# A change to a kernel

A Trainium2 kernel in raw Bass. Each change is traced through the code before it is run; then its result is given, and at the end why.

## The inputs

From the reference program:

~~~python
kernel_name = 'mk_perceiver_d4_seqx_r4_52ba4f'
~~~

The reference program's inputs, by name, type and shape:

~~~text
x: float32 [16, 64, 256]
ctx_1024: float32 [16, 1601, 256]
mask_BxSxS2_bk1: bool [16, 64, 1601]
mask_1xSxS2_ff0: float32 [1, 64, 1601]
L0_attn_wq: float32 [256, 64]
L0_attn_bq: float32 [64]
L0_attn_wqc: float32 [64, 128]
L0_attn_bqc: float32 [128]
L0_attn_wqr: float32 [256, 128]
L0_attn_bqr: float32 [128]
L0_attn_wkv: float32 [256, 64]
L0_attn_bkv: float32 [64]
L0_attn_wkr: float32 [256, 128]
L0_attn_bkr: float32 [128]
L0_attn_wkc: float32 [64, 128]
L0_attn_bkc: float32 [128]
L0_attn_wv: float32 [64, 256]
L0_attn_bv: float32 [256]
L0_attn_wo: float32 [256, 256]
L0_attn_bo: float32 [256]
L0_ffn_Wg: float32 [8, 256]
L0_ffn_W1: float32 [8, 682, 256]
L0_ffn_W2: float32 [8, 682, 256]
L0_ffn_W3: float32 [8, 256, 682]
L1_xattn_Wq: float32 [256, 512]
L1_xattn_Wk: float32 [256, 512]
L1_xattn_Wv: float32 [256, 512]
L1_xattn_Wo: float32 [512, 256]
L1_xattn_bo: float32 [256]
L1_attn_w_qkv: float32 [768, 256]
L1_attn_b_qkv: float32 [768]
L1_attn_w_out: float32 [256, 256]
L1_attn_b_out: float32 [256]
L1_ffn_w1: float32 [1024, 256]
L1_ffn_conv_w: float32 [1024, 1, 3]
L1_ffn_conv_b: float32 [1024]
L1_ffn_w2: float32 [256, 1024]
L2_xattn_kernel_q: float32 [1, 1, 256, 256]
L2_xattn_kernel_k: float32 [1, 1, 256, 256]
L2_xattn_kernel_v: float32 [1, 1, 256, 256]
L2_xattn_bias_q: float32 [256]
L2_xattn_bias_k: float32 [256]
L2_xattn_bias_v: float32 [256]
L2_attn_Wq: float32 [256, 256]
L2_attn_Wk: float32 [256, 256]
L2_attn_Wv: float32 [256, 256]
L2_attn_Wfc: float32 [256, 256]
L2_attn_bfc: float32 [256]
L2_attn_gamma: float32 [256]
L2_attn_beta: float32 [256]
L2_ffn_wg_red: float32 [16, 256]
L2_ffn_wg: float32 [8, 16]
L2_ffn_w1: float32 [8, 256, 1024]
L2_ffn_b1: float32 [8, 1024]
L2_ffn_w2: float32 [8, 1024, 256]
L2_ffn_b2: float32 [8, 256]
L3_attn_cpe1_w: float32 [256, 1, 3]
L3_attn_cpe1_b: float32 [256]
L3_attn_norm1_g: float32 [256]
L3_attn_norm1_b: float32 [256]
L3_attn_in_w: float32 [256, 256]
L3_attn_in_b: float32 [256]
L3_attn_actp_w: float32 [256, 256]
L3_attn_actp_b: float32 [256]
L3_attn_dwc_w: float32 [256, 1, 3]
L3_attn_dwc_b: float32 [256]
L3_attn_qk_w: float32 [256, 512]
L3_attn_qk_b: float32 [512]
L3_attn_lepe_w: float32 [256, 1, 3]
L3_attn_lepe_b: float32 [256]
L3_attn_out_w: float32 [256, 256]
L3_attn_out_b: float32 [256]
L3_attn_cpe2_w: float32 [256, 1, 3]
L3_attn_cpe2_b: float32 [256]
L3_attn_norm2_g: float32 [256]
L3_attn_norm2_b: float32 [256]
L3_attn_fc1_w: float32 [256, 1024]
L3_attn_fc1_b: float32 [1024]
L3_attn_fc2_w: float32 [1024, 256]
L3_attn_fc2_b: float32 [256]
L3_ffn_router_w: float32 [8, 256]
L3_ffn_w1: float32 [8, 256, 1024]
L3_ffn_w2: float32 [8, 1024, 256]
~~~

## The kernel

This version passes the check below. Parts that the changes do not touch are left out, as marked.

~~~python
from contextlib import ExitStack
import numpy as np
import concourse.bass as bass
from concourse import mybir
F32 = mybir.dt.float32
U32 = mybir.dt.uint32
U8 = mybir.dt.uint8
BF16 = mybir.dt.bfloat16
ALU = mybir.AluOpType
ACT = mybir.ActivationFunctionType
AX = mybir.AxisListType
P = 128
B, S, D = 16, 64, 256
M = 1601
TOK = B * S
NT = TOK // P
DC = D // P
# ... lines 18 to 20 left out
BANK = 512
# ... lines 22 to 24 left out
E8 = 8
PAIRS = H16 // 2
PAIR_F = 2 * HD
NEG = -1.0e30
# ... lines 29 to 34 stand in the diff
    ("L0_bq", 1), ("L0_bkv", 1), ("L0_bqc", 1), ("L0_bkc", 1), ("L0_bqr", 1), ("L0_bkr", 1),
    ("L0_bqr_sw", 1), ("L0_bkr_sw", 1), ("L1a_bqk", 4), ("L1f_cw", 24), ("L1f_cb", 8),
# ... lines 37 to 47 left out
class Signal:
    def __init__(self, nc, ctx, name, credit=0):
        self.sem = ctx.enter_context(nc.semaphore(name))
        self.credit = credit
    def at(self, count):
        return count + self.credit
class Kit:
    pass
def give_credits(nc, signals):
    with nc.Block() as block:
        @block.sync
        def _(sp):
            for s in signals:
                if s.credit:
                    sp.sem_inc(s.sem, s.credit)
class Job:
    def __init__(self, groups, by, drain):
        self.groups, self.by, self.drain = groups, by, drain
def matmul_pass(nc, k, jobs, loaded=()):
# ... lines 67 to 69 left out
    for job in jobs:
        if job.by == "act":
            na += 1
            nth.append((k.act_drained, base_a + na))
        else:
            nv += 1
            nth.append((k.dve_drained, base_v + nv))
    with nc.Block() as block:
        @block.tensor
        def _(pe):
            for sem, value in loaded:
                pe.wait_ge(sem, value)
            for j, job in enumerate(jobs):
# ... lines 83 to 93 left out
                last.then_inc(k.filled, 1)
        @block.scalar
        def _(act):
            for j, job in enumerate(jobs):
                if job.by == "act":
                    act.wait_ge(k.filled, base_f + j + 1)
                    job.drain(act, k.ps[:, j % 8, :]).then_inc(k.act_drained, 1)
        @block.vector
        def _(dve):
            for j, job in enumerate(jobs):
                if job.by == "dve":
                    dve.wait_ge(k.filled, base_f + j + 1)
                    job.drain(dve, k.ps[:, j % 8, :]).then_inc(k.dve_drained, 1)
# ... lines 107 to 114 left out
        def _(sp):
            for dst, src in copies:
                sp.dma_start(dst, src).then_inc(k.weights, 16)
# ... lines 118 to 140 left out
        def _(act):
            act.wait_ge(k.ln_step, base + 2 * NT + 1)
            act.activation(k.rstd[:, 1, :], k.rstd[:, 0, :], ACT.Sqrt).then_inc(k.ln_root, 1)
# ... lines 144 to 160 left out
def add_transposed(nc, k, srcT, dst, add=True):
    jobs = []
    for t in range(NT):
        groups = [(lambda bank, c=c: bank[:, c * P:(c + 1) * P], [(srcT[:, c, t * P:(t + 1) * P], None)])
                  for c in range(DC)]
# ... lines 166 to 172 left out
def linear_jobs(wt, xT, kchunks, width, drain, by="act", krows=P):
# ... lines 174 to 182 left out
def residual_linear(nc, k, xT, w, kchunks, bias_row, dst, loaded=(), add=True):
    jobs = []
    for t in range(NT):
        products = [(xT[:, c, t * P:(t + 1) * P], w[:, c, :]) for c in range(kchunks)]
# ... lines 187 to 195 left out
def softmax_cross_attention(nc, k, name, ins, heads16, q_all):
    TPB = PAIRS if heads16 else 4
    U = 2 * TPB
    with ExitStack() as ctx:
        def sb(n, shape, dt=F32):
            return ctx.enter_context(nc.sbuf_tensor(f"{name}_{n}", shape, dt))
        def signal(n, credit=0):
            return Signal(nc, ctx, f"{name}_{n}", credit)
        rows_sb = sb("rows", [P, 2, KT, D])
# ... lines 205 to 218 left out
        loaded = [signal(f"loaded{j}") for j in range(2)]
# ... lines 220 to 225 left out
        t_filled = signal("t_filled", 8)
# ... lines 227 to 233 left out
        S_BANK, T_BANK, O_BANK = 0, 4, 6
        n_loads = 5 if heads16 else 3
# ... lines 236 to 431 left out
        def sb(n, shape, dt=F32):
            return ctx.enter_context(nc.sbuf_tensor(f"{name}_{n}", shape, dt))
        def signal(n, credit=0):
            return Signal(nc, ctx, f"{name}_{n}", credit)
        RPB = (KT + 1) // 2
        NR = 2 * RPB
        rows_sb = sb("rows", [P, 2, KT, D])
# ... lines 439 to 442 left out
        loaded = [signal(f"loaded{j}") for j in range(2)]
# ... lines 444 to 447 left out
        o_taken = signal("o_taken", 2)
# ... lines 449 to 508 left out
            def _(act):
                with act.Fori(0, B // 2) as i:
                    for r in range(NR):
                        act.wait_ge(s_filled.sem, i * (4 * NR) + 4 * (r + 1))
                        act.wait_ge(av_done.sem, i * NR + av_done.at(r - 1))
                        for x, t in enumerate(tiles_of(r)):
                            rows = key_rows(t)
                            act.activation(w_sb[0:rows, r % 2, x, :, :].rearrange("p g (r n) -> p r g n", n=P),
                                           k.ps[0:rows, 0:4, x * D:(x + 1) * D].rearrange(
                                               "p r (g n) -> p r g n", n=P), ACT.Silu).then_inc(s_taken.sem, 1)
# ... lines 519 to 533 left out
        last = dve.scalar_tensor_tensor(out[:, g * 8:(g + 1) * 8, :],
                                        xT[:, g:g + 1, bass.ds(at, S)].broadcast_to((P, 8, S)), scale,
                                        k.blocks8[:].unsqueeze(2).broadcast_to((P, 8, S)), ALU.mult, ALU.mult)
# ... lines 537 to 547 left out
        def sb(n, shape, dt=F32):
            return ctx.enter_context(nc.sbuf_tensor(f"{name}_{n}", shape, dt))
        def signal(n, credit=0):
            return Signal(nc, ctx, f"{name}_{n}", credit)
# ... lines 552 to 558 left out
        loaded = [signal(f"loaded{j}") for j in range(2)]
# ... lines 560 to 575 left out
            def _(sp):
                with sp.Fori(0, B // 2) as i:
                    for j in range(2):
                        sp.wait_ge(av_done.sem, i * 2 + av_done.at(j - 1))
                        sp.dma_start(ctxT[:, j, :, :], ins["ctxT"][i * 2 + j].rearrange("c p n -> p c n")
                                     ).then_inc(loaded[j].sem, 16)
            @block.gpsimd
            def _(pool):
                with pool.Fori(0, B // 2) as i:
                    for j in range(2):
                        pool.wait_ge(av_done.sem, i * 2 + av_done.at(j - 1))
                        pool.tensor_copy(q_sb[:, j, :, :], qT[:, :, bass.ds(i * P + j * S, S)]
                                         ).then_inc(q_ready.sem, 1)
# ... lines 589 to 680 left out
def self_attention(nc, k, name, qT, kT, v_all, attT, softmax, eps=0.0):
    with ExitStack() as ctx:
        def sb(n, shape, dt=F32):
            return ctx.enter_context(nc.sbuf_tensor(f"{name}_{n}", shape, dt))
        def signal(n, credit=0):
            return Signal(nc, ctx, f"{name}_{n}", credit)
# ... lines 687 to 702 left out
        t_filled = signal("t_filled")
# ... lines 704 to 706 left out
        done = signal("done", 1)
        step = signal("step")
        give_credits(nc, [wT_ready, av_done, taken, done])
        with nc.Block() as block:
            @block.gpsimd
            def _(pool):
                with pool.Fori(0, B // 2) as i:
                    for j in range(2):
                        pool.wait_ge(av_done.sem, i * 2 + av_done.at(j - 1))
                        pool.tensor_copy(kb[:, j, :, :], kT[:, :, bass.ds(i * P + j * S, S)]).then_inc(ready.sem, 1)
                        pool.tensor_copy(vb[:, j, :], v_all[:, i * 2 + j, :]).then_inc(ready.sem, 1)
# ... lines 718 to 765 left out
            def _(dve):
                with dve.Fori(0, B // 2) as i:
                    per_body = 8
                    count = [0]
                    def link(ins_):
                        count[0] += 1
                        ins_.then_inc(step.sem, 1)
                        dve.wait_ge(step.sem, i * per_body + count[0])
# ... lines 774 to 779 left out
                    if softmax:
# ... lines 781 to 789 left out
                        for j in range(2):
# ... lines 791 to 793 left out
                            dve.tensor_tensor(w[:, j, :, :], w[:, j, :, :], mxs[:, j, :].unsqueeze(2).broadcast_to(
                                (P, PAIRS, S)), ALU.mult).then_inc(w_ready.sem, 1)
# ... lines 796 to 806 left out
                    for j in range(2):
                        out = attT[:, :, bass.ds(i * P + j * S, S)]
                        dve.wait_ge(av_done.sem, i * 2 + av_done.at(j + 1))
                        dve.wait_ge(done.sem, i * 2 + done.at(j))
# ... lines 811 to 824 left out
                        if softmax:
                            dve.tensor_reduce(out, summed, AX.X, ALU.add).then_inc(done.sem, 1)
                        else:
                            dve.tensor_scalar(den[:], den[:], eps, None, ALU.add)
                            link(dve.tensor_reduce(num[:], summed, AX.X, ALU.add))
# ... lines 830 to 966 stand in the diff
        def _(dve):
            def link(ins_):
                k.n_dve_link += 1
                ins_.then_inc(k.dve_link, 1)
                dve.wait_ge(k.dve_link, k.n_dve_link)
            steps(dve, link)
def scalar_block(nc, k, steps):
    with nc.Block() as block:
        @block.scalar
        def _(act):
            def link(ins_):
                k.n_act_link += 1
                ins_.then_inc(k.act_link, 1)
                act.wait_ge(k.act_link, k.n_act_link)
            steps(act, link)
# ... lines 982 to 994 stand in the diff
            link(dve.max_index(idx[:, t, :], top[:, t, :], logits[:, t, :]))
        link(dve.tensor_copy(idxf[:], idx[:]))
        for r in range(2):
            link(dve.tensor_tensor(hot[:, :, r, :], k.iota8[:].unsqueeze(1).broadcast_to((P, NT, E8)),
                                   idxf[:, :, r:r + 1].broadcast_to((P, NT, E8)), ALU.is_equal))
# ... lines 1000 to 1016 stand in the diff
    matmul_pass(nc, k, [Job(groups, "dve", lambda e, bank: e.tensor_copy(
        logits[:].rearrange("p t e -> p (t e)"), bank[:, 0:NT * E8]))], [loaded])
def conv3(dve, link, out, src, w, bias, batches=B):
# ... lines 1020 to 1024 left out
class Stage:
    def __init__(self, nc, name):
        self.nc, self.name, self.ctx = nc, name, ExitStack()
# ... lines 1028 to 1032 left out
    def sb(self, n, shape, dt=F32):
        return self.ctx.enter_context(self.nc.sbuf_tensor(f"{self.name}_{n}", shape, dt))
# ... lines 1035 to 1040 left out
def stage_L0_attn(nc, k, ins):
    normed(nc, k)
    with Stage(nc, "L0a") as st:
# ... lines 1044 to 1052 left out
        loaded = load_block(nc, k, copies)
# ... lines 1054 to 1059 left out
        for n, bias in (("q", "L0_bq"), ("kv", "L0_bkv")):
            jobs += linear_jobs(w["w" + n], k.xnT, DC, 64, add_bias(k.col(bias), ACT.Gelu)(cT[n]))
        for n in "qk":
            for x, (suffix, table) in enumerate((("", k.rope_cos), ("_sw", k.rope_sin))):
                def drain(e, bank, m, n_, n=n, x=x, suffix=suffix, table=table):
# ... lines 1065 to 1068 left out
                jobs += linear_jobs(w[f"w{n}r{suffix}"], k.xnT, DC, 128, drain, by="dve")
# ... lines 1070 to 1077 left out
        for pair in range(B // 2):
            groups = [(lambda bank, h=h: bank[0:S, h * D:(h + 1) * D],
# ... lines 1080 to 1090 left out
def stage_L0_ffn(nc, k, ins):
    normed(nc, k)
    with Stage(nc, "L0f") as st:
# ... lines 1094 to 1103 stand in the diff
        INNER, HDIM = 512, 64
        IC = INNER // P
        q_ctx = st.sb("q_ctx", [P, B, 2, BANK])
        with Stage(nc, "L1q") as s2:
# ... lines 1108 to 1113 left out
            for h in range(8):
                r = HDIM * (h % 2)
                for f in range(DC):
                    for n in range(NHALF):
                        products = [(wkT[r:r + HDIM, h // 2, f * P:(f + 1) * P],
# ... lines 1119 to 1127 left out
        loaded = load_block(nc, k, [(wv[:], wk(ins["L1x_Wv"])), (wo[:], wk(ins["L1x_Wo"]))])
        accT = st.sb("accT", [P, DC, 8, TOK])
        oT = st.sb("oT", [P, IC, TOK])
        rows = q_ctx[:].rearrange("p b f n -> p b (f n)")
        jobs = []
        for b in range(B):
            for f in range(DC):
                groups = [(lambda bank, t=t: bank[:, t * P:(t + 1) * P],
# ... lines 1136 to 1156 left out
        loaded = load_block(nc, k, [(wqkv[:], wk(ins["L1a_wqkv"])), (wo[:], wk(ins["L1a_wo"]))])
# ... lines 1158 to 1161 left out
        bias = k.col("L1a_bqk")
# ... lines 1163 to 1186 left out
    def steps(dve, link):
        link(dve.tensor_reduce(amax[:], src[:], AX.X, ALU.max, apply_absolute_value=True))
        link(dve.tensor_scalar(amax[:], amax[:], 1e-5, None, ALU.max))
        link(dve.reciprocal(inv[:], amax[:]))
        link(dve.tensor_scalar(sc[:], inv[:], 127.0, None, ALU.mult))
        link(dve.reciprocal(inv[:], sc[:]))
        link(dve.tensor_tensor(src[:], src[:], sc[:].unsqueeze(2).broadcast_to((P, NT, width)), ALU.mult))
        round_clip(dve, link, src[:], -128.0, 127.0)
        link(dve.tensor_tensor(src[:], src[:], inv[:].unsqueeze(2).broadcast_to((P, NT, width)), ALU.mult))
    vector_block(nc, k, steps)
def quantise_weight(nc, k, st, name, w, chunks, width):
    part, mean, sc = (st.sb(name + n, [P, 1]) for n in ("part", "mean", "scale"))
# ... lines 1199 to 1203 left out
    def steps(dve, link):
        link(dve.reciprocal(sc[:], mean[:]))
        link(dve.tensor_scalar(w[:], w[:], sc[:, 0:1], None, ALU.mult))
        round_clip(dve, link, w[:], -1.0, 1.0)
    vector_block(nc, k, steps)
    return mean
def stage_L1_ffn(nc, k, ins):
    HID = 1024
    HC = HID // P
    layer_norm(nc, k, k.x, k.xn, 1e-5)
    with Stage(nc, "L1f") as st:
        w1, w2 = st.sb("w1", [P, DC, HID]), st.sb("w2", [P, HC, D])
        loaded = load_block(nc, k, [(w1[:], wk(ins["L1f_w1"])), (w2[:], wk(ins["L1f_w2"]))])
# ... lines 1217 to 1252 left out
        def _(dve):
            dve.wait_ge(*loaded)
# ... lines 1255 to 1260 left out
        loaded = load_block(nc, k, [
            (wq[:], wk(ins["L2x_wq"])), (wkk[:], wk(ins["L2x_wk"])), (wv[:], wk(ins["L2x_wv"])),
            (maskT[:, 0:KFULL, :], ins["maskT"][0:KFULL * P, :].rearrange("(t p) q -> p t q", p=P)),
            (maskT[0:KREST, KFULL, :], ins["maskT"][KFULL * P:M, :])])
        matmul_pass(nc, k, linear_jobs(wq, k.xnT, DC, D, add_bias(k.col("L2x_bq"), ACT.Relu)(qT)), [loaded])
        relu_cross_attention(nc, k, "L2c", ins, wkk, wv, qT, maskT, loaded)
def stage_L2_attn(nc, k, ins):
    normed(nc, k)
    with Stage(nc, "L2a") as st:
        w = {n: st.sb(n, [P, DC, D]) for n in ("wq", "wk", "wv", "wfc")}
        loaded = load_block(nc, k, [(w[n][:], wk(ins["L2a_" + n])) for n in w])
# ... lines 1272 to 1282 left out
        for t in range(NT):
            products = [(qT[:, c, t * P:(t + 1) * P], kT[:, c, t * P:(t + 1) * P]) for c in range(DC)]
# ... lines 1285 to 1287 left out
        def shift(dve, link):
# ... lines 1289 to 1298 left out
        for n in range(2):
            groups = [(lambda bank, t=t: bank[:, t * P:(t + 1) * P], [(s[:, 4 * n + t, :], None)]) for t in range(4)]
# ... lines 1301 to 1309 left out
        to_features(nc, k, k.xn, k.xnT, scale=k.col("L2a_gamma"), bias=k.col("L2a_beta"))
        residual_linear(nc, k, k.xnT, w["wfc"], DC, "L2a_bfc", k.x)
def stage_L2_ffn(nc, k, ins):
    normed(nc, k)
    with Stage(nc, "L2f") as st:
        GD = 16
        redT, wg = st.sb("redT", [P, DC, GD]), st.sb("wg", [E8, GD])
        wgT = st.sb("wgT", [GD, E8])
        loaded = load_block(nc, k, [(redT[:], wk(ins["L2f_redT"])), (wg[:], ins["L2f_wg"])])
        sq, norm = st.sb("sq", [E8, GD]), st.sb("norm", [E8, 1])
# ... lines 1320 to 1327 stand in the diff
            link(dve.tensor_reduce(norm[:], sq[:], AX.X, ALU.add))
        vector_block(nc, k, squares)
# ... lines 1330 to 1342 left out
        groups = [(lambda bank, t=t: bank[:, t * E8:(t + 1) * E8], [(xr[:, t * P:(t + 1) * P], wgT[:])])
# ... lines 1344 to 1346 left out
        def pick(dve, link):
# ... lines 1348 to 1350 left out
            link(dve.tensor_copy(idxf[:], idx[:]))
            link(dve.tensor_tensor(ex[:], logits[:], top[:, :, 0:1].broadcast_to((P, NT, E8)), ALU.subtract))
# ... lines 1353 to 1366 stand in the diff
        attT = st.sb("attT", [P, DC, TOK])
        silu_cross_attention(nc, k, "L3c", ins, attT)
        add_transposed(nc, k, attT, k.x)
def stage_L3_attn(nc, k, ins):
    normed(nc, k)
    HID = 1024
    with Stage(nc, "L3a") as st:
# ... lines 1374 to 1376 left out
        loaded = load_block(nc, k, [(w[n][:], wk(ins["L3a_" + n])) for n in w])
# ... lines 1378 to 1389 left out
        add_transposed(nc, k, u, tok, add=False)
        layer_norm(nc, k, tok, tok, 1e-5)
        to_features(nc, k, tok, k.xnT, scale=k.col("L3_n1g"), bias=k.col("L3_n1b"))
# ... lines 1393 to 1402 left out
        with Stage(nc, "L3q") as s2:
# ... lines 1404 to 1454 left out
            for c in range(DC):
                for n in range(NHALF):
                    groups = [(lambda bank, b=b: bank[:, b * S:(b + 1) * S],
# ... lines 1458 to 1480 left out
        add_transposed(nc, k, u, tok, add=False)
        vector_block(nc, k, lambda dve, link: link(dve.tensor_tensor(k.x[:], k.x[:], tok[:], ALU.add)))
        layer_norm(nc, k, tok, tok, 1e-5)
        to_features(nc, k, tok, k.xnT, scale=k.col("L3_n2g"), bias=k.col("L3_n2b"))
# ... lines 1485 to 1487 left out
CAPACITY = int(1.25 * TOK / E8 * 2)
def stage_L3_ffn(nc, k, ins):
    normed(nc, k)
    with Stage(nc, "L3f") as st:
# ... lines 1492 to 1516 stand in the diff
    p = np.arange(P)
# ... lines 1518 to 1523 left out
    t["causal_rows"] = np.where(np.arange(S)[None] > p[:, None] % S, NEG, 0.0)
# ... lines 1525 to 1531 stand in the diff
    t["rope_cos"] = np.cos(ang)
# ... lines 1533 to 1542 left out
    return np.concatenate([np.asarray(t[n], np.float32).reshape(P, w) for n, w in CONSTS], axis=1)
def build(nc, ins, out, stages=STAGES):
    with ExitStack() as ctx:
        k = Kit()
        def sb(name, shape, dt=F32):
            return ctx.enter_context(nc.sbuf_tensor(name, shape, dt))
        def sem(name):
            return ctx.enter_context(nc.semaphore(name))
        k.ps = ctx.enter_context(nc.psum_tensor("ps", [P, 8, BANK], F32))
        k.x, k.xn, k.xnT = sb("x", [P, NT, D]), sb("xn", [P, NT, D]), sb("xnT", [P, DC, TOK])
        k.stats, k.mv, k.rstd = sb("stats", [P, NT, 6]), sb("mv", [P, NT, 2]), sb("rstd", [P, 3, NT])
        consts = sb("consts_sb", [P, N_CONST])
        def table(name):
            names = [n for n, _ in CONSTS]
# ... lines 1557 to 1563 stand in the diff
        k.ones_row = k.ones64
        cols, rows = sb("cols_sb", [P, NCOLS]), sb("rows_sb", [1, len(ROWS), D])
        k.col = lambda n: cols[:, COL_AT[n][0]:COL_AT[n][0] + COL_AT[n][1]]
        k.row = lambda n: rows[0:1, ROWS.index(n), :]
        k.filled, k.act_drained, k.dve_drained = sem("filled"), sem("act_drained"), sem("dve_drained")
# ... lines 1569 to 1574 stand in the diff
            def _(sp):
                sp.dma_start(k.x[:], ins["x"].rearrange("(t p) d -> p t d", p=P)).then_inc(k.start, 16)
# ... lines 1577 to 1583 stand in the diff
            @block.sync
            def _(sp):
                sp.dma_start(out.rearrange("(t p) d -> p t d", p=P), k.x[:]).then_inc(k.stored, 16)
                sp.wait_ge(k.stored, 16)
# ... lines 1588 to 1650 left out
    ins = {n[3:]: nc.dram_tensor(n, x.shape, mybir.dt.from_np(x.dtype), kind="ExternalInput").ap()
           for n, x in arrays.items()}
# ... lines 1653 to 1656 left out
~~~

## The check

Each version is built for the chip and then run in the instruction-level simulator with its race detector on. The run must end, and the outputs must be finite and agree with the reference within bounds. A version can fail by a data race, a semaphore race, a deadlock, NaN or inf, wrong values, a read of memory that it has not written, or a refusal by the build. The simulator fills memory that was never written with NaN and refuses most reads of bytes that still belong to an earlier tile.

## Change 1, to the kernel above

~~~diff
--- before.py
+++ after.py
@@ -29,6 +29,7 @@
 START = 64
 CHUNKS = [(c, min(BANK, M - c)) for c in range(0, M, BANK)]
 NCH = len(CHUNKS)
+ZERO_PARTS = 3
 def key_rows(t):
     return P if t < KFULL else KREST
 COLS = [
@@ -830,137 +831,247 @@
                             link(dve.reciprocal(den[:], den[:]))
                             dve.tensor_tensor(out, num[:], den[:], ALU.mult).then_inc(done.sem, 1)
                     assert count[0] == per_body
-def experts(nc, k, name, w_in, w_gate, w_out, hidden, gates, b_in=None, b_out=None):
+def expert_tiles(choices):
+    return (TOK * choices + E8 * (P - 1)) // P
+def place_tokens(nc, k, st, hot, choices, kept=None):
+    W = choices * E8
+    tiles = expert_tiles(choices)
+    count = st.sb("count", [P, NT + 1, W])
+    row, row_u = st.sb("row", [P, NT, choices]), st.sb("row_u", [P, NT, choices], U32)
+    total, used = st.sb("total", [P, E8]), st.sb("used", [P, E8])
+    pairwise, before = st.sb("pairwise", [P, E8, E8]), st.sb("before", [P, E8])
+    shift = st.sb("shift", [P, W])
+    past, owner = st.sb("past", [P, tiles, E8]), st.sb("owner", [P, tiles])
+    owner_u = st.sb("owner_u", [P, tiles], U32)
+    groups = []
+    for t in range(NT + 1):
+        products = [(k.ones64[:], hot[:, s, :]) for s in range(t)]
+        if t < NT:
+            products.append((k.upto[:], hot[:, t, :]))
+        groups.append((lambda bank, t=t: bank[:, t * W:(t + 1) * W], products))
+    matmul_pass(nc, k, [Job(groups, "dve", lambda e, bank: e.tensor_copy(
+        count[:].rearrange("p t w -> p (t w)"), bank[:, 0:(NT + 1) * W]))])
+    def over_e(ap, n):
+        return ap.unsqueeze(2).broadcast_to((P, n, E8))
+    def along(ap, n):
+        return ap.unsqueeze(1).broadcast_to((P, n, E8))
+    def steps(dve, link):
+        link(dve.tensor_reduce(total[:], count[:, NT, :].rearrange("p (r e) -> p e r", e=E8), AX.X, ALU.add))
+        link(dve.tensor_scalar(before[:], k.iota[:, 0:E8], float(P), None, ALU.mult))
+        link(dve.tensor_tensor(pairwise[:], over_e(total[:], E8), along(before[:], E8), ALU.is_gt))
+        link(dve.tensor_reduce(used[:], pairwise[:], AX.X, ALU.add))
+        link(dve.tensor_tensor(pairwise[:], over_e(k.iota[:, 0:E8], E8), along(k.iota[:, 0:E8], E8), ALU.is_gt))
+        link(dve.tensor_tensor(pairwise[:], pairwise[:], along(used[:], E8), ALU.mult))
+        link(dve.tensor_reduce(before[:], pairwise[:], AX.X, ALU.add))
+        link(dve.tensor_tensor(used[:], used[:], before[:], ALU.add))
+        link(dve.tensor_tensor(past[:], along(used[:], tiles), over_e(k.iota[:, 0:tiles], tiles), ALU.is_le))
+        link(dve.tensor_reduce(owner[:], past[:], AX.X, ALU.add))
+        link(dve.tensor_scalar(owner[:], owner[:], float(E8 - 1), None, ALU.min))
+        link(dve.tensor_copy(owner_u[:], owner[:]))
+        for r in range(choices):
+            link(dve.tensor_scalar(shift[:, r * E8:(r + 1) * E8], before[:], float(P), -1.0, ALU.mult, ALU.add))
+        if choices > 1:
+            link(dve.tensor_tensor(shift[:, E8:W], shift[:, E8:W], count[:, NT, 0:E8], ALU.add))
+        if kept is not None:
+            within = st.sb("within", [P, NT, W])
+            link(dve.tensor_scalar(within[:], count[:, 0:NT, :], float(CAPACITY), None, ALU.is_le))
+            link(dve.tensor_tensor(within[:], within[:], hot, ALU.mult))
+            link(dve.tensor_reduce(kept, within[:].rearrange("p t (r e) -> p t r e", e=E8), AX.X, ALU.add))
+        link(dve.tensor_tensor(count[:, 0:NT, :], count[:, 0:NT, :],
+                               shift[:].unsqueeze(1).broadcast_to((P, NT, W)), ALU.add))
+        link(dve.tensor_tensor(count[:, 0:NT, :], count[:, 0:NT, :], hot, ALU.mult))
+        link(dve.tensor_reduce(row[:], count[:, 0:NT, :].rearrange("p t (r e) -> p t r e", e=E8), AX.X, ALU.add))
+        link(dve.tensor_copy(row_u[:], row[:]))
+    vector_block(nc, k, steps)
+    return row_u, owner_u
+def experts(nc, k, name, w_in, w_gate, w_out, hidden, rows, owner, gates, choices, b_in=None, b_out=None):
+    gated = w_gate is not None
     MT = (hidden + P - 1) // P
     HW = [min(P, hidden - m * P) for m in range(MT)]
+    full_w2 = hidden % P == 0
+    tiles = expert_tiles(choices)
+    whole = hidden // P
+    sorted_out = nc.dram_tensor(f"{name}_sorted_out", (tiles * P, D), F32).ap()
     with ExitStack() as ctx:
         def sb(n, shape, dt=F32):
             return ctx.enter_context(nc.sbuf_tensor(f"{name}_{n}", shape, dt))
         def signal(n, credit=0):
             return Signal(nc, ctx, f"{name}_{n}", credit)
         w1 = sb("w1", [P, 2, DC, hidden])
-        wg = sb("wg", [P, 2, DC, hidden]) if w_gate is not None else None
+        wg = sb("wg", [P, 2, DC, hidden]) if gated else None
         w2 = sb("w2", [P, 2, MT, D])
         b1 = sb("b1", [P, 2, MT]) if b_in is not None else None
         b2 = sb("b2", [1, 2, D]) if b_out is not None else None
-        hid = sb("hid", [P, 2, MT, BANK])
-        sig = sb("sig", [P, 2, BANK]) if w_gate is not None else None
-        gcol = sb("gcol", [P, 2, NT])
-        gated = w_gate is not None
+        tokens = sb("tokens", [P, 2, D])
+        tokT = sb("tokT", [P, 2, DC, P])
+        sig = sb("sig", [P, 2, P]) if gated else None
+        hid = sb("hid", [P, 2, MT, P])
+        y = sb("y", [P, 2, D])
+        n_loads = 2 + gated + (not full_w2) + (b_in is not None) + (b_out is not None)
         RING = 2 if gated else 4
-        loaded = [signal(f"loaded{j}") for j in range(2)]
-        g_ready = signal("g_ready")
+        tok_loaded = [signal(f"tok_loaded{j}") for j in range(2)]
+        w_loaded = [signal(f"w_loaded{j}") for j in range(2)]
+        t_filled = signal("t_filled", 1)
+        t_taken = signal("t_taken")
         h_filled = signal("h_filled")
-        sig_done = signal("sig_done")
-        h_taken = signal("h_taken", 4)
-        o_filled = signal("o_filled", 20)
-        o_taken = signal("o_taken", 16)
-        give_credits(nc, [h_taken, o_filled, o_taken])
-        HB = 4 * MT
-        full_w2 = HW[-1] == P
-        n_loads = 2 + gated + (not full_w2) + (b_in is not None) + (b_out is not None)
-        ORDER = [("h", 0), ("h", 1), ("o", 0), ("h", 2), ("o", 1), ("h", 3), ("o", 2), ("o", 3)]
+        sig_done = signal("sig_done") if gated else None
+        h_taken = signal("h_taken", RING)
+        o_filled = signal("o_filled", 2)
+        o_taken = signal("o_taken", 2)
+        y_stored = signal("y_stored")
+        y_free = signal("y_free", 2)
+        scattered = signal("scattered")
+        give_credits(nc, [t_filled, h_taken, o_filled, o_taken, y_free])
+        with nc.Block() as block:
+            @block.gpsimd
+            def _(pool):
+                pool.wait_ge(k.zeroed, 16 * ZERO_PARTS)
+                for t in range(NT):
+                    for r in range(choices):
+                        pool.indirect_dma_start(k.sorted_in, bass.IndirectOffsetOnAxis(rows[:, t, r:r + 1], 0),
+                                                k.xn[:, t, :], None).then_inc(scattered.sem, 16)
+                pool.wait_ge(scattered.sem, 16 * NT * choices)
+        def over_tiles(engine, body):
+            with engine.Fori(0, tiles // 2) as i:
+                for j in range(2):
+                    body(i, j)
+            if tiles % 2:
+                body(tiles // 2, 0)
         with nc.Block() as block:
             @block.sync
             def _(sp):
-                with sp.Fori(0, E8 // 2) as i:
+                def body(i, j):
+                    n = i * 2 + j
+                    e = nc.values_load(owner[0:1, bass.ds(n, 1)], [mybir.EngineType.SP], min_val=0, max_val=E8 - 1,
+                                       skip_runtime_bounds_check_because="place_tokens clamps it to 0..7")
+                    sp.wait_ge(o_filled.sem, i * 2 + o_filled.at(j - 1))
+                    sp.sem_inc(k.tick, 1)
+                    sp.dma_start(tokens[:, j, :], k.sorted_in[bass.ds(n * P, P), :]
+                                 ).then_inc(tok_loaded[j].sem, 16)
+                    done = w_loaded[j].sem
+                    sp.dma_start(w1[:, j, :, :], w_in[e].rearrange("(c p) n -> p c n", p=P)).then_inc(done, 16)
+                    if gated:
+                        sp.dma_start(wg[:, j, :, :], w_gate[e].rearrange("(c p) n -> p c n", p=P)).then_inc(done, 16)
+                    if b_in is not None:
+                        sp.dma_start(b1[:, j, :], b_in[e]).then_inc(done, 16)
+                    if b_out is not None:
+                        sp.dma_start(b2[:, j, :], b_out[e]).then_inc(done, 16)
+                    sp.dma_start(w2[:, j, 0:whole, :],
+                                 w_out[e][0:whole * P, :].rearrange("(c p) n -> p c n", p=P)).then_inc(done, 16)
+                    if not full_w2:
+                        sp.dma_start(w2[0:HW[-1], j, whole, :], w_out[e][whole * P:hidden, :]).then_inc(done, 16)
+                over_tiles(sp, body)
+            @block.tensor
+            def _(pe):
+                def transposes(i, j):
+                    pe.wait_ge(tok_loaded[j].sem, i * 16 + 16)
+                    pe.sem_inc(k.tick, 1)
+                    for c in range(DC):
+                        last = pe.transpose(k.ps[:, 4 + j, c * P:(c + 1) * P], tokens[:, j, c * P:(c + 1) * P],
+                                            k.ident[:])
+                    last.then_inc(t_filled.sem, 1)
+                def body(i, j, more=True):
+                    pe.wait_ge(t_taken.sem, i * 2 + (j + 1))
+                    pe.wait_ge(w_loaded[j].sem, i * (16 * n_loads) + 16 * n_loads)
+                    for m in range(MT):
+                        job = j * MT + m
+                        pe.wait_ge(h_taken.sem, i * (2 * MT) + h_taken.at(job - RING + 1))
+                        for x, w in enumerate((w1, wg) if gated else (w1,)):
+                            bank = (2 * (job % 2) + x) if gated else job % 4
+                            for c in range(DC):
+                                last = pe.matmul(k.ps[0:HW[m], bank, 0:P], w[:, j, c, m * P:m * P + HW[m]],
+                                                 tokT[:, j, c, :], start=(c == 0), stop=(c == DC - 1))
+                        last.then_inc(h_filled.sem, 1)
+                    if more:
+                        transposes(i + (j == 1), 1 - j)
+                    pe.wait_ge(o_taken.sem, i * 2 + o_taken.at(j - 1))
+                    for m in range(MT):
+                        pe.wait_ge(h_taken.sem, i * (2 * MT) + h_taken.at(j * MT + m + 1))
+                        last = pe.matmul(k.ps[:, 6 + j, 0:D], hid[0:HW[m], j, m, :], w2[0:HW[m], j, m, :],
+                                         start=(m == 0), stop=(m == MT - 1 and b2 is None))
+                    if b2 is not None:
+                        last = pe.matmul(k.ps[:, 6 + j, 0:D], k.ones_row[0:1, :], b2[0:1, j, :],
+                                         start=False, stop=True)
+                    last.then_inc(o_filled.sem, 1)
+                transposes(0, 0)
+                with pe.Fori(0, tiles // 2) as i:
                     for j in range(2):
-                        e = i * 2 + j
-                        sp.wait_ge(o_filled.sem, i * 16 + o_filled.at(8 * (j + 1) - 16))
-                        sp.dma_start(w1[:, j, :, :], w_in[e].rearrange("(c p) n -> p c n", p=P)
-                                     ).then_inc(loaded[j].sem, 16)
+                        body(i, j)
+                body(tiles // 2, 0, False)
+            @block.scalar
+            def _(act):
+                def body(i, j):
+                    act.wait_ge(o_filled.sem, i * 2 + o_filled.at(j - 1))
+                    act.sem_inc(k.tick, 1)
+                    for m in range(MT):
+                        job = j * MT + m
+                        act.wait_ge(h_filled.sem, i * (2 * MT) + (job + 1))
                         if gated:
-                            sp.dma_start(wg[:, j, :, :], w_gate[e].rearrange("(c p) n -> p c n", p=P)
-                                         ).then_inc(loaded[j].sem, 16)
-                        whole = hidden // P
-                        sp.dma_start(w2[:, j, 0:whole, :],
-                                     w_out[e, 0:whole * P, :].rearrange("(c p) n -> p c n", p=P)
-                                     ).then_inc(loaded[j].sem, 16)
-                        if not full_w2:
-                            sp.dma_start(w2[0:HW[-1], j, whole, :], w_out[e, whole * P:hidden, :]
-                                         ).then_inc(loaded[j].sem, 16)
-                        if b_in is not None:
-                            sp.dma_start(b1[:, j, :], b_in[e]).then_inc(loaded[j].sem, 16)
-                        if b_out is not None:
-                            sp.dma_start(b2[:, j, :], b_out[e]).then_inc(loaded[j].sem, 16)
+                            act.wait_ge(h_taken.sem, i * (2 * MT) + h_taken.at(job - 1))
+                            act.activation(sig[0:HW[m], job % 2, :], k.ps[0:HW[m], 2 * (job % 2), 0:P],
+                                           ACT.Silu).then_inc(sig_done.sem, 1)
+                        else:
+                            bias = b1[:, j, m:m + 1] if b1 is not None else 0.0
+                            act.activation(hid[:, j, m, :], k.ps[:, job % 4, 0:P], ACT.Gelu, bias=bias
+                                           ).then_inc(h_taken.sem, 1)
+                over_tiles(act, body)
+            @block.vector
+            def _(dve):
+                def take_transposed(i, j):
+                    dve.wait_ge(t_filled.sem, i * 2 + t_filled.at(j + 1))
+                    dve.tensor_copy(tokT[:, j, :, :].rearrange("p c n -> p (c n)"), k.ps[:, 4 + j, 0:D]
+                                    ).then_inc(t_taken.sem, 1)
+                def body(i, j, more=True):
+                    if gated:
+                        dve.wait_ge(o_filled.sem, i * 2 + o_filled.at(j - 1))
+                        dve.sem_inc(k.tick, 1)
+                        for m in range(MT):
+                            job = j * MT + m
+                            dve.wait_ge(sig_done.sem, i * (2 * MT) + (job + 1))
+                            dve.tensor_tensor(hid[0:HW[m], j, m, :], sig[0:HW[m], job % 2, :],
+                                              k.ps[0:HW[m], 2 * (job % 2) + 1, 0:P], ALU.mult
+                                              ).then_inc(h_taken.sem, 1)
+                    if more:
+                        take_transposed(i + (j == 1), 1 - j)
+                    dve.wait_ge(y_free.sem, i * 2 + y_free.at(j - 1))
+                    dve.wait_ge(o_filled.sem, i * 2 + o_filled.at(j + 1))
+                    dve.tensor_copy(y[:, j, :], k.ps[:, 6 + j, 0:D]).then_inc(o_taken.sem, 1)
+                take_transposed(0, 0)
+                with dve.Fori(0, tiles // 2) as i:
+                    for j in range(2):
+                        body(i, j)
+                body(tiles // 2, 0, False)
             @block.gpsimd
             def _(pool):
-                with pool.Fori(0, E8 // 2) as i:
-                    for j in range(2):
-                        pool.wait_ge(o_taken.sem, i * 16 + o_taken.at(8 * (j + 1) - 16))
-                        pool.tensor_copy(gcol[:, j, :], gates[:, i * 2 + j, :]).then_inc(g_ready.sem, 1)
-            @block.tensor
-            def _(pe):
-                with pe.Fori(0, E8 // 2) as i:
-                    for what, p in ORDER:
-                        j, n = p // 2, p % 2
-                        if what == "h":
-                            if n == 0:
-                                pe.wait_ge(loaded[j].sem, i * 16 * n_loads + 16 * n_loads)
-                            for m in range(MT):
-                                job = p * MT + m
-                                pe.wait_ge(h_taken.sem, i * HB + h_taken.at(job - RING + 1))
-                                for x, w in enumerate((w1, wg) if gated else (w1,)):
-                                    bank = (2 * (job % 2) + x) if gated else job % 4
-                                    for c in range(DC):
-                                        last = pe.matmul(k.ps[0:HW[m], bank, :], w[:, j, c, m * P:m * P + HW[m]],
-                                                         k.xnT[:, c, n * BANK:(n + 1) * BANK],
-                                                         start=(c == 0), stop=(c == DC - 1))
-                                last.then_inc(h_filled.sem, 1)
-                        else:
-                            pe.wait_ge(h_taken.sem, i * HB + h_taken.at((p + 1) * MT))
-                            for tt in range(4):
-                                job = p * 4 + tt
-                                pe.wait_ge(o_taken.sem, i * 16 + o_taken.at(job - 3))
-                                for m in range(MT):
-                                    last = pe.matmul(k.ps[:, 4 + tt, 0:D], hid[0:HW[m], n, m, tt * P:(tt + 1) * P],
-                                                     w2[0:HW[m], j, m, :], start=(m == 0),
-                                                     stop=(m == MT - 1 and b2 is None))
-                                if b2 is not None:
-                                    last = pe.matmul(k.ps[:, 4 + tt, 0:D], k.ones_row[0:1, :], b2[0:1, j, :],
-                                                     start=False, stop=True)
-                                last.then_inc(o_filled.sem, 1)
-            @block.scalar
-            def _(act):
-                with act.Fori(0, E8 // 2) as i:
-                    for p in range(4):
-                        j, n = p // 2, p % 2
-                        for m in range(MT):
-                            job = p * MT + m
-                            act.wait_ge(h_filled.sem, i * HB + (job + 1))
-                            if gated:
-                                act.wait_ge(h_taken.sem, i * HB + h_taken.at(job - 1))
-                                act.activation(sig[0:HW[m], job % 2, :], k.ps[0:HW[m], 2 * (job % 2), :],
-                                               ACT.Silu).then_inc(sig_done.sem, 1)
-                            else:
-                                if m == 0:
-                                    act.wait_ge(o_filled.sem, i * 16 + o_filled.at(4 * (p - 2) + 4))
-                                bias = b1[:, j, m:m + 1] if b1 is not None else 0.0
-                                act.activation(hid[:, n, m, :], k.ps[:, job % 4, :], ACT.Gelu, bias=bias
-                                               ).then_inc(h_taken.sem, 1)
+                def body(i, j):
+                    pool.wait_ge(o_taken.sem, i * 2 + o_taken.at(j + 1))
+                    pool.sem_inc(k.tick, 1)
+                    pool.dma_start(sorted_out[bass.ds((i * 2 + j) * P, P), :], y[:, j, :]
+                                   ).then_inc(y_stored.sem, 16)
+                    pool.wait_ge(y_stored.sem, i * 32 + (16 * j + 16))
+                    pool.sem_inc(y_free.sem, 1)
+                over_tiles(pool, body)
+    with ExitStack() as ctx:
+        back = ctx.enter_context(nc.sbuf_tensor(f"{name}_back", [P, NT, choices, D], F32))
+        fetched = Signal(nc, ctx, f"{name}_fetched")
+        with nc.Block() as block:
+            @block.gpsimd
+            def _(pool):
+                for t in range(NT):
+                    for r in range(choices):
+                        pool.indirect_dma_start(back[:, t, r, :], None, sorted_out,
+                                                bass.IndirectOffsetOnAxis(rows[:, t, r:r + 1], 0)
+                                                ).then_inc(fetched.sem, 16)
             @block.vector
             def _(dve):
-                with dve.Fori(0, E8 // 2) as i:
-                    for what, p in ORDER:
-                        j, n = p // 2, p % 2
-                        if what == "h":
-                            for m in range(MT if gated else 0):
-                                job = p * MT + m
-                                if m == 0:
-                                    dve.wait_ge(o_filled.sem, i * 16 + o_filled.at(4 * (p - 2) + 4))
-                                dve.wait_ge(sig_done.sem, i * HB + (job + 1))
-                                dve.tensor_tensor(hid[0:HW[m], n, m, :], sig[0:HW[m], job % 2, :],
-                                                  k.ps[0:HW[m], 2 * (job % 2) + 1, :], ALU.mult
-                                                  ).then_inc(h_taken.sem, 1)
-                        else:
-                            for tt in range(4):
-                                job, t = p * 4 + tt, 4 * n + tt
-                                if job % 8 == 0:
-                                    dve.wait_ge(g_ready.sem, i * 2 + (j + 1))
-                                dve.wait_ge(o_filled.sem, i * 16 + o_filled.at(job + 1))
-                                dve.wait_ge(o_taken.sem, i * 16 + o_taken.at(job - 7))
-                                dve.scalar_tensor_tensor(k.x[:, t, :], k.ps[:, 4 + tt, 0:D], gcol[:, j, t:t + 1],
-                                                         k.x[:, t, :], ALU.mult, ALU.add).then_inc(o_taken.sem, 1)
+                for r in range(choices):
+                    for t in range(NT):
+                        dve.wait_ge(fetched.sem, 16 * NT * choices)
+                        if r:
+                            dve.wait_ge(k.dve_link, k.n_dve_link + t + 1)
+                        dve.scalar_tensor_tensor(k.x[:, t, :], back[:, t, r, :], gates[:, t, r:r + 1],
+                                                 k.x[:, t, :], ALU.mult, ALU.add).then_inc(k.dve_link, 1)
+        k.n_dve_link += NT * choices
 def vector_block(nc, k, steps):
     with nc.Block() as block:
         @block.vector
@@ -982,13 +1093,10 @@
 def add_bias(col, func):
     return lambda out: lambda e, bank, m, n: e.activation(
         out[0:bank.shape[0], m, n * BANK:(n + 1) * BANK], bank, func, bias=col[0:bank.shape[0], m:m + 1])
-def top2_gates(nc, k, sb, gates, logits, top, keep=None):
-    idx = sb("idx", [P, NT, 8], U32)
-    idxf = sb("idxf", [P, NT, 8])
-    hot = sb("hot", [P, NT, 2, E8])
-    gap = sb("gap", [P, NT])
-    g2 = sb("g2", [P, NT, 2])
-    part = sb("part", [P, NT, 2, E8])
+def top2_gates(nc, k, st, logits, top, kept=None):
+    idx, idxf = st.sb("idx", [P, NT, 8], U32), st.sb("idxf", [P, NT, 8])
+    hot = st.sb("hot", [P, NT, 2, E8])
+    gap, g2 = st.sb("gap", [P, NT]), st.sb("g2", [P, NT, 2])
     def first(dve, link):
         for t in range(NT):
             link(dve.max(top[:, t, :], logits[:, t, :]))
@@ -1000,17 +1108,15 @@
         link(dve.tensor_tensor(gap[:], top[:, :, 1], top[:, :, 0], ALU.subtract))
     vector_block(nc, k, first)
     scalar_block(nc, k, lambda act, link: link(act.activation(g2[:, :, 1], gap[:], ACT.Exp)))
-    if keep is not None:
-        keep(hot)
+    rows, owner = place_tokens(nc, k, st, hot[:].rearrange("p t r e -> p t (r e)"), 2, kept)
     def second(dve, link):
         link(dve.tensor_scalar(gap[:], g2[:, :, 1], 1.0, None, ALU.add))
         link(dve.reciprocal(g2[:, :, 0], gap[:]))
         link(dve.tensor_tensor(g2[:, :, 1], g2[:, :, 1], g2[:, :, 0], ALU.mult))
-        for r in range(2):
-            link(dve.tensor_tensor(part[:, :, r, :], hot[:, :, r, :],
-                                   g2[:, :, r:r + 1].broadcast_to((P, NT, E8)), ALU.mult))
-        link(dve.tensor_tensor(gates[:].rearrange("p e t -> p t e"), part[:, :, 0, :], part[:, :, 1, :], ALU.add))
+        if kept is not None:
+            link(dve.tensor_tensor(g2[:], g2[:], kept, ALU.mult))
     vector_block(nc, k, second)
+    return rows, owner, g2
 def router_logits(nc, k, wgT, logits, loaded):
     groups = [(lambda bank, t=t: bank[:, t * E8:(t + 1) * E8],
                [(k.xnT[:, c, t * P:(t + 1) * P], wgT[:, c, :]) for c in range(DC)]) for t in range(NT)]
@@ -1094,10 +1200,9 @@
         wgT = st.sb("wgT", [P, DC, E8])
         loaded = load_block(nc, k, [(wgT[:], wk(ins["L0_Wg"]))])
         logits, top = st.sb("logits", [P, NT, E8]), st.sb("top", [P, NT, E8])
-        gates = st.sb("gates", [P, E8, NT])
         router_logits(nc, k, wgT, logits, loaded)
-        top2_gates(nc, k, st.sb, gates, logits, top)
-        experts(nc, k, "L0e", ins["L0_W1"], ins["L0_W2"], ins["L0_W3"], 682, gates)
+        rows, owner, gates = top2_gates(nc, k, st, logits, top)
+        experts(nc, k, "L0e", ins["L0_W1"], ins["L0_W2"], ins["L0_W3"], 682, rows, owner, gates, 2)
 def stage_L1_cross(nc, k, ins):
     normed(nc, k)
     with Stage(nc, "L1x") as st:
@@ -1320,8 +1425,7 @@
         xr = st.sb("xr", [GD, TOK])
         logits, top = st.sb("logits", [P, NT, E8]), st.sb("top", [P, NT, 8])
         idx, idxf = st.sb("idx", [P, NT, 8], U32), st.sb("idxf", [P, NT, 8])
-        ex, score = st.sb("ex", [P, NT, E8]), st.sb("score", [P, NT])
-        gates = st.sb("gates", [P, E8, NT])
+        ex, score = st.sb("ex", [P, NT, E8]), st.sb("score", [P, NT, 1])
         vector_wait(nc, k, loaded)
         def squares(dve, link):
             link(dve.tensor_tensor(sq[:], wg[:], wg[:], ALU.mult))
@@ -1353,14 +1457,14 @@
         vector_block(nc, k, pick)
         scalar_block(nc, k, lambda act, link: link(act.activation(ex[:], ex[:], ACT.Exp)))
         def score_gates(dve, link):
-            link(dve.tensor_reduce(score[:], ex[:], AX.X, ALU.add))
-            link(dve.reciprocal(score[:], score[:]))
+            link(dve.tensor_reduce(score[:, :, 0], ex[:], AX.X, ALU.add))
+            link(dve.reciprocal(score[:, :, 0], score[:, :, 0]))
             link(dve.tensor_tensor(ex[:], k.iota8[:].unsqueeze(1).broadcast_to((P, NT, E8)),
                                    idxf[:, :, 0:1].broadcast_to((P, NT, E8)), ALU.is_equal))
-            link(dve.tensor_tensor(gates[:].rearrange("p e t -> p t e"), ex[:],
-                                   score[:].unsqueeze(2).broadcast_to((P, NT, E8)), ALU.mult))
         vector_block(nc, k, score_gates)
-        experts(nc, k, "L2e", ins["L2f_w1"], None, ins["L2f_w2"], 1024, gates, ins["L2f_b1"], ins["L2f_b2"])
+        rows, owner = place_tokens(nc, k, st, ex[:], 1)
+        experts(nc, k, "L2e", ins["L2f_w1"], None, ins["L2f_w2"], 1024, rows, owner, score, 1,
+                ins["L2f_b1"], ins["L2f_b2"])
 def stage_L3_cross(nc, k, ins):
     normed(nc, k)
     with Stage(nc, "L3x") as st:
@@ -1492,25 +1596,14 @@
         wgT = st.sb("wgT", [P, DC, E8])
         loaded = load_block(nc, k, [(wgT[:], wk(ins["L3f_router"]))])
         logits, top = st.sb("logits", [P, NT, E8]), st.sb("top", [P, NT, E8])
-        gates = st.sb("gates", [P, E8, NT])
+        kept = st.sb("kept", [P, NT, 2])
         router_logits(nc, k, wgT, logits, loaded)
-        def keep(hot):
-            W = 2 * E8
-            count = st.sb("count", [P, NT, W])
-            groups = []
-            flat = hot[:].rearrange("p t r e -> p t (r e)")
-            for t in range(NT):
-                products = [(k.ones64[:], flat[:, s, :]) for s in range(t)] + [(k.upto[:], flat[:, t, :])]
-                groups.append((lambda bank, t=t: bank[:, t * W:(t + 1) * W], products))
-            matmul_pass(nc, k, [Job(groups, "dve", lambda e, bank: e.tensor_scalar(
-                count[:].rearrange("p t w -> p (t w)"), bank[:, 0:NT * W], float(CAPACITY), None, ALU.is_le))])
-            vector_block(nc, k, lambda dve, link: link(dve.tensor_tensor(flat, flat, count[:], ALU.mult)))
-        top2_gates(nc, k, st.sb, gates, logits, top, keep)
-        experts(nc, k, "L3e", ins["L3f_w1"], None, ins["L3f_w2"], 1024, gates)
+        rows, owner, gates = top2_gates(nc, k, st, logits, top, kept[:])
+        experts(nc, k, "L3e", ins["L3f_w1"], None, ins["L3f_w2"], 1024, rows, owner, gates, 2)
 STAGES = [stage_L0_cross, stage_L0_attn, stage_L0_ffn, stage_L1_cross, stage_L1_attn, stage_L1_ffn,
           stage_L2_cross, stage_L2_attn, stage_L2_ffn, stage_L3_cross, stage_L3_attn, stage_L3_ffn]
 CONSTS = [("ident", P), ("ones64", P), ("parity", 2), ("blocks8", 8), ("same_head", P), ("causal_rows", S),
-          ("causal_keys", S), ("causal_tile", P), ("upto", P), ("iota8", E8),
+          ("causal_keys", S), ("causal_tile", P), ("upto", P), ("iota", 24),
           ("rope_cos", S), ("rope_sin", S), ("rotation", DC * P)]
 N_CONST = sum(w for _, w in CONSTS)
 def constants():
@@ -1525,7 +1618,7 @@
     t["causal_keys"] = (p[:, None] % S <= np.arange(S)[None])
     t["causal_tile"] = np.where((p[:, None] // S == p[None] // S) & (p[None] <= p[:, None]), 0.0, NEG)
     t["upto"] = (p[:, None] <= p[None])
-    t["iota8"] = np.broadcast_to(np.arange(E8)[None], (P, E8))
+    t["iota"] = np.broadcast_to(np.arange(24)[None], (P, 24))
     half = P // 2
     inv = (np.float32(1.0) / np.float32(10000.0) ** (np.arange(0, P, 2, dtype=np.float32) / np.float32(P)))
     ang = (np.arange(S, dtype=np.float32)[None] * inv[p % half][:, None]).astype(np.float32)
@@ -1557,7 +1650,8 @@
             at = sum(w for _, w in CONSTS[:names.index(name)])
             return consts[:, at:at + CONSTS[names.index(name)][1]]
         k.ident, k.ones64, k.parity, k.blocks8 = table("ident"), table("ones64"), table("parity"), table("blocks8")
-        k.same_head, k.upto, k.iota8 = table("same_head"), table("upto"), table("iota8")
+        k.same_head, k.upto, k.iota = table("same_head"), table("upto"), table("iota")
+        k.iota8 = k.iota[:, 0:E8]
         k.causal_rows, k.causal_keys, k.causal_tile = table("causal_rows"), table("causal_keys"), table("causal_tile")
         k.rope_cos, k.rope_sin = table("rope_cos"), table("rope_sin")
         k.rotation = table("rotation").rearrange("p (c n) -> p c n", n=P)
@@ -1569,6 +1663,8 @@
         k.weights, k.ln_step, k.ln_root = sem("weights"), sem("ln_step"), sem("ln_root")
         k.dve_link, k.act_link, k.start, k.stored = sem("dve_link"), sem("act_link"), sem("start"), sem("stored")
         k.tick = sem("tick")
+        k.sorted_in = nc.dram_tensor("sorted_in", (expert_tiles(2) * P, D), F32).ap()
+        k.zeroed, k.zeros_made = sem("zeroed"), sem("zeros_made")
         k.n_filled = k.n_act = k.n_dve = k.n_weights = k.n_ln = k.n_root = k.n_dve_link = k.n_act_link = 0
         with nc.Block() as block:
             @block.sync
@@ -1577,7 +1673,16 @@
                 sp.dma_start(consts[:], ins["consts"]).then_inc(k.start, 16)
                 sp.dma_start(cols[:], ins["cols"]).then_inc(k.start, 16)
                 sp.dma_start(rows[:], ins["rows"]).then_inc(k.start, 16)
+                sp.wait_ge(k.zeros_made, 1)
+                for part in range(ZERO_PARTS):
+                    n = min(NT, expert_tiles(2) - part * NT)
+                    sp.dma_start(k.sorted_in.rearrange("(t p) d -> p t d", p=P)[:, part * NT:part * NT + n, :],
+                                 k.xn[:, 0:n, :]).then_inc(k.zeroed, 16)
                 sp.wait_ge(k.start, START)
+                sp.wait_ge(k.zeroed, 16 * ZERO_PARTS)
+            @block.vector
+            def _(dve):
+                dve.memset(k.xn[:], 0.0).then_inc(k.zeros_made, 1)
         for stage in stages:
             stage(nc, k, ins)
         with nc.Block() as block:
~~~

### Trace

1. Hunks in order.
- `ZERO_PARTS = 3`.
- `experts` is replaced by `expert_tiles`, `place_tokens` and a sorted `experts`: new SBUF tiles, PSUM banks 0-3, 4-5 and 6-7, DRAM `k.sorted_in` and `sorted_out`, about a dozen signals, and a gather into `back`.
- `top2_gates` returns `rows, owner, g2`; the dense `gates` tile goes.
- L0, L2 and L3 callers change; `score` gains a last axis; `keep` becomes `kept`.
- `iota8` widens to `iota`, 24 columns.
- Start block: memset of `k.xn`, three zeroing DMAs into `sorted_in`.

2. Tile counts. `expert_tiles(2)` = (2048 + 1016)//128 = 23; `expert_tiles(1)` = 2040//128 = 15. The sum of ceilings over eight experts cannot exceed these. Both are odd, so the unconditional `body(tiles // 2, 0, False)` on PE and DVE agrees with the `if tiles % 2` of `over_tiles`: 11 trips of two plus tile 22, or 7 plus tile 14. `k.iota[:, 0:tiles]` needs 23 of 24. The zeroing takes n = 8, 8, 7, which covers 23 tiles in three DMAs, matching `16 * ZERO_PARTS` = 48.

3. Are the row numbers right? Group t of `count` is `ones64` over tiles below t plus `upto` (k<=m) on tile t, an inclusive running count. Group 8 holds totals. 9*16 = 144 columns fit one 512-column bank. `used` counts m in 0..7 with total > 128m, which is the ceiling up to 1024; a token's two choices are separate experts, so 1024 is the maximum. `before` sums `used[f]` for f < e. `shift` = 128*before - 1, and the second choice adds `count[:, NT, 0:E8]`, the first choice's totals. Rows are therefore unique and lie in 0..2943. This matters because the Trainium skill's DMA page says duplicate scatter indices keep one writer. `owner` counts experts whose inclusive end is <= tile; unused tiles give 8, clamped to 7.

4. Does `kept` keep the old rule? It compares the inclusive count per (r, e) with 320 before `shift` is added, then masks with `hot`. The removed code made the same per-column comparison. The instruction order inside `steps` keeps the unshifted count, and every instruction passes through `link`. `second` multiplies g2 by it after normalising, as the dense product did.

5. Who writes `k.xn` before the scatter? Each caller starts with `normed(nc, k)`, and the old code used `k.xnT`. `normed`'s body is left out; it takes no affine argument, and printed callers that apply one name scale and bias explicitly. Nothing printed between rewrites `k.xn`. The unseen line cannot be settled further.

6. Start block. The memset increments `zeros_made`; SP waits 1, issues, then waits `zeroed` 48 before leaving. Later writes of `k.xn` cannot overtake the reads. Unused rows of `sorted_in` hold zero or old finite tokens, so no NaN enters.

7. Scatter: 8*choices DMAs share `scattered`, and the only wait is for the full total, so partial counts cannot mislead. The earlier stage's reads of `sorted_in` each met a `tok_loaded` wait on PE before their block closed. That DRAM reuse is ordered.

8. SP, tile n = 2i+j. The wait `i * 2 + o_filled.at(j - 1)` is n+1 with credit 2, so n-1 real outputs: n=0 gives 1, already credited; n=2 needs output 0; n=22 needs outputs up to 20. Slot j was last used by tile n-2, whose transposes, matmuls and bias reads all precede that output. Loads per tile: L0 has w1, wg, w2 whole and w2 rest, n_loads 4; L2 has w1, b1, b2, w2, n_loads 4; L3 has 2. Each agrees with the issued DMAs, and the next group on that semaphore cannot start early.

9. PE transposes and copies. `t_filled` has credit 1 and DVE waits n+2, so real n+1. Does `transposes(i + (j == 1), 1 - j)` overwrite an unread bank? Tile n+1 goes to bank 4+(1-j), last filled by n-1; body n has waited `t_taken` >= n+1, which covers it. DVE then writes `tokT[:, 1-j]`, whose tile n-1 reads are earlier matmuls; the skill's PSUM page says matmuls complete in program order, so `t_filled` covers them. At i=10, j=1 tile 22 is transposed, and the tail transposes nothing.

10. Hidden jobs, g = i*2MT+job. `h_taken.at(job - RING + 1)` means real g-RING+1. Ungated: ring 4, banks g%4, 2MT=16. Gated: ring 2, banks 0/1 and 2/3, 2MT=12. Both cycles line up across trips and the tail. `sig` slot: ACT waits real g-1, so job g-2 has been multiplied. `hid` slot j: ACT (or DVE when gated) waits output n-2. Output matmul m waits real j*MT+m+1. L0's last chunk uses HW 42 in every operand, so partitions above 42 are never read.

11. Outputs: PE waits real n-1 `o_taken`, so bank 6+j is free. DVE waits `y_free` real n-1 and `o_filled` real n+1. Pool waits `o_taken` n+1, stores, waits `y_stored` at 16(n+1), then increments. Every y slot is landed in DRAM before reuse.

12. Can this cycle? Body n of PE needs tokens n+1, whose SP wait needs output n-1, already issued in body n-1. DVE takes n+1 after gated products n, which PE filled before its transposes. Output n then follows. Trip 0 starts from credits: `o_filled` 2, `o_taken` 2, `y_free` 2, `h_taken` RING. No cycle appears, and the tail asks for no count beyond those made.

13. Gather: waits 16*8*choices in full. For r=1, the wait `n_dve_link + t + 1` lies on the r=0 write of the same `x[:, t]`; the total is added afterwards. `back` is 16 KiB, allocated after the weights are released and their block closed. `hid` shrank from 32 KiB to 8 KiB, so space is easier.

14. Legality: GpSimd touches only SBUF and DRAM; DVE reads one PSUM operand per instruction; offsets are U32 [P, 1] columns. `values_load` reads `owner_u`, linked and block-closed beforehand; its index runs 0..22. Default kind of `nc.dram_tensor` and register use inside `Fori` are not shown.

15. Forecast: a pass. The riskiest new access is DVE's write of `tokT[:, 1-j]` beside PE's reads, closed by `t_filled` after the in-order matmuls. The remaining doubt is the unseen `normed` and the builder's handling of `values_load`.

Verdict before the run: it passes the check (chance of passing: 82 in 100).

### Result

The version passed the check.

## Why change 1 passed

A near version failed with a semaphore race:

~~~text
SemaphoreRace: SP (I-3291) increments semaphore 140:L0e_tok_loaded from 16 to 32 and is not ordered after PE (I-3327)'s wait for it >= 16, which can be met by SP (I-3261) (incremented it to 16) and also by this update: on hardware the wait may pass after either.
~~~

From that version to this one (the hunks that bear on the fault; 6 others are left out):

~~~diff
--- before.py
+++ after.py
@@ -910,5 +910,5 @@
         n_loads = 2 + gated + (not full_w2) + (b_in is not None) + (b_out is not None)
         RING = 2 if gated else 4
-        tok_loaded = signal("tok_loaded")
+        tok_loaded = [signal(f"tok_loaded{j}") for j in range(2)]
         w_loaded = [signal(f"w_loaded{j}") for j in range(2)]
         t_filled = signal("t_filled", 1)
@@ -946,5 +947,6 @@
                     sp.wait_ge(o_filled.sem, i * 2 + o_filled.at(j - 1))
                     sp.sem_inc(k.tick, 1)
-                    sp.dma_start(tokens[:, j, :], k.sorted_in[bass.ds(n * P, P), :]).then_inc(tok_loaded.sem, 16)
+                    sp.dma_start(tokens[:, j, :], k.sorted_in[bass.ds(n * P, P), :]
+                                 ).then_inc(tok_loaded[j].sem, 16)
                     done = w_loaded[j].sem
                     sp.dma_start(w1[:, j, :, :], w_in[e].rearrange("(c p) n -> p c n", p=P)).then_inc(done, 16)
@@ -963,5 +965,5 @@
             def _(pe):
                 def transposes(i, j):
-                    pe.wait_ge(tok_loaded.sem, i * 32 + (16 * j + 16))
+                    pe.wait_ge(tok_loaded[j].sem, i * 16 + 16)
                     pe.sem_inc(k.tick, 1)
                     for c in range(DC):
~~~

The place most easily broken is the token prefetch. SP may load tiles 0 and 1 without any real output, because `sp.wait_ge(o_filled.sem, i * 2 + o_filled.at(j - 1))` asks for 1 and then 2, and the credit is 2. Two loads can thus be in flight before PE's first wait passes.

The near version put both on one `tok_loaded` and had PE wait for `i * 32 + (16 * j + 16)`, which is 16 for tile 0. Tile 1's load, likely I-3291, takes the count from 16 to 32 with nothing ordering it after PE's wait (I-3327) or after tile 0's increment; the message says the wait may pass after either update. The Trainium skill's DMA page gives the chip's side: engines finish independently, so two DMAs sharing a semaphore can fill the count before the first has landed, and each slot in flight needs its own.

This version has `tok_loaded[j]`, and PE waits `i * 16 + 16`. The next increment on slot j belongs to tile n+2, whose SP wait needs n+1 real outputs. Output n is issued by PE after its wait for tile n, so that later increment is ordered after the wait. The deciding rule comes from the message and that page.

The trace in hindsight. The forecast was right. Step 8 decided it: SP's wait is n+1 with credit 2, hence n-1 real outputs, so slot j refills for tile n+2 only after output n. Its closing words, "the next group on that semaphore cannot start early", follow the weight load counts; `tok_loaded`, the semaphore the near version lost, is never examined as two loads in flight, though the same gate covers it. Step 15 named `tokT` as the riskiest access instead. Step 5 rests on the left-out body of `normed`, and step 14 leaves the DRAM default kind and registers inside `Fori` open; the pass settles these for the build and the simulator. A chip run is not run.

To carry over. When a loop prefetches tiles by DMA into two slots, and both slots' loads can be in flight while the consumer waits for one slot, check that each slot has its own completion semaphore and that its next increment beyond the count waited for is gated behind the consumer's wait for the previous ones, or behind the previous increments themselves.
